# Vector-engine accumulation of the layer-1 tile sums: intermediate results kept in PSUM banks instead of SBUF, with the bank release points moved

A Trainium2 kernel in raw Bass, reviewed for correctness before it was run.

## The reference

~~~python
import numpy as np
import jax
import jax.numpy as jnp
def _softmax(x, axis=-1):
    return jax.nn.softmax(x, axis=axis)
def _gelu(x):
    return jax.nn.gelu(x, approximate=True)
def _silu(x):
    return jax.nn.silu(x)
def _sigmoid(x):
    return jax.nn.sigmoid(x)
def _layernorm(x, axis=-1, eps=1e-05):
    m = jnp.mean(x, axis=axis, keepdims=True)
    v = jnp.var(x, axis=axis, keepdims=True)
    return (x - m) / jnp.sqrt(v + eps)
def _scatter_add(tgt, idx, src, axis=0):
    return tgt.at[idx].add(src)
def _segment_sum(src, seg, n):
    return jax.ops.segment_sum(src, seg, n)
kernel_name = 'mk_dlrm_tower_d1_rec_r8_8ad175'
def setup_inputs(seed: int=0):
    np.random.seed(seed)
    _w = jnp.asarray
    def _rec_inputs():
        import jax
        import jax.numpy as jnp
        _tk = jax.random.key(seed)
        dense_ctx = jax.random.normal(jax.random.fold_in(_tk, 190), (1024, 16), jnp.float32)
        ids = jnp.stack([jax.random.randint(jax.random.fold_in(_tk, 200 + f), (1024,), 0, v, jnp.int32) for f, v in enumerate([12500, 125000, 125000, 1250, 1250, 1250, 1250, 1250, 12500, 125000, 12500, 12500, 1250, 1000, 1250, 12500, 12500, 125000, 125000, 125000, 1000, 1000, 125000, 1250, 125000, 1000, 12500, 125000, 125000, 125000, 125000, 1250, 1250, 1250, 1000, 1250, 1250, 125000, 125000])], axis=1)
        tbl_0 = 0.05 * jax.random.normal(jax.random.fold_in(_tk, 500 + 0), (12500, 16), jnp.float32)
        tbl_1 = 0.05 * jax.random.normal(jax.random.fold_in(_tk, 500 + 1), (125000, 16), jnp.float32)
        tbl_2 = 0.05 * jax.random.normal(jax.random.fold_in(_tk, 500 + 2), (125000, 16), jnp.float32)
        tbl_3 = 0.05 * jax.random.normal(jax.random.fold_in(_tk, 500 + 3), (1250, 16), jnp.float32)
        tbl_4 = 0.05 * jax.random.normal(jax.random.fold_in(_tk, 500 + 4), (1250, 16), jnp.float32)
        tbl_5 = 0.05 * jax.random.normal(jax.random.fold_in(_tk, 500 + 5), (1250, 16), jnp.float32)
        tbl_6 = 0.05 * jax.random.normal(jax.random.fold_in(_tk, 500 + 6), (1250, 16), jnp.float32)
        tbl_7 = 0.05 * jax.random.normal(jax.random.fold_in(_tk, 500 + 7), (1250, 16), jnp.float32)
        tbl_8 = 0.05 * jax.random.normal(jax.random.fold_in(_tk, 500 + 8), (12500, 16), jnp.float32)
        tbl_9 = 0.05 * jax.random.normal(jax.random.fold_in(_tk, 500 + 9), (125000, 16), jnp.float32)
        tbl_10 = 0.05 * jax.random.normal(jax.random.fold_in(_tk, 500 + 10), (12500, 16), jnp.float32)
        tbl_11 = 0.05 * jax.random.normal(jax.random.fold_in(_tk, 500 + 11), (12500, 16), jnp.float32)
        tbl_12 = 0.05 * jax.random.normal(jax.random.fold_in(_tk, 500 + 12), (1250, 16), jnp.float32)
        tbl_13 = 0.05 * jax.random.normal(jax.random.fold_in(_tk, 500 + 13), (1000, 16), jnp.float32)
        tbl_14 = 0.05 * jax.random.normal(jax.random.fold_in(_tk, 500 + 14), (1250, 16), jnp.float32)
        tbl_15 = 0.05 * jax.random.normal(jax.random.fold_in(_tk, 500 + 15), (12500, 16), jnp.float32)
        tbl_16 = 0.05 * jax.random.normal(jax.random.fold_in(_tk, 500 + 16), (12500, 16), jnp.float32)
        tbl_17 = 0.05 * jax.random.normal(jax.random.fold_in(_tk, 500 + 17), (125000, 16), jnp.float32)
        tbl_18 = 0.05 * jax.random.normal(jax.random.fold_in(_tk, 500 + 18), (125000, 16), jnp.float32)
        tbl_19 = 0.05 * jax.random.normal(jax.random.fold_in(_tk, 500 + 19), (125000, 16), jnp.float32)
        tbl_20 = 0.05 * jax.random.normal(jax.random.fold_in(_tk, 500 + 20), (1000, 16), jnp.float32)
        tbl_21 = 0.05 * jax.random.normal(jax.random.fold_in(_tk, 500 + 21), (1000, 16), jnp.float32)
        tbl_22 = 0.05 * jax.random.normal(jax.random.fold_in(_tk, 500 + 22), (125000, 16), jnp.float32)
        tbl_23 = 0.05 * jax.random.normal(jax.random.fold_in(_tk, 500 + 23), (1250, 16), jnp.float32)
        tbl_24 = 0.05 * jax.random.normal(jax.random.fold_in(_tk, 500 + 24), (125000, 16), jnp.float32)
        tbl_25 = 0.05 * jax.random.normal(jax.random.fold_in(_tk, 500 + 25), (1000, 16), jnp.float32)
        tbl_26 = 0.05 * jax.random.normal(jax.random.fold_in(_tk, 500 + 26), (12500, 16), jnp.float32)
        tbl_27 = 0.05 * jax.random.normal(jax.random.fold_in(_tk, 500 + 27), (125000, 16), jnp.float32)
        tbl_28 = 0.05 * jax.random.normal(jax.random.fold_in(_tk, 500 + 28), (125000, 16), jnp.float32)
        tbl_29 = 0.05 * jax.random.normal(jax.random.fold_in(_tk, 500 + 29), (125000, 16), jnp.float32)
        tbl_30 = 0.05 * jax.random.normal(jax.random.fold_in(_tk, 500 + 30), (125000, 16), jnp.float32)
        tbl_31 = 0.05 * jax.random.normal(jax.random.fold_in(_tk, 500 + 31), (1250, 16), jnp.float32)
        tbl_32 = 0.05 * jax.random.normal(jax.random.fold_in(_tk, 500 + 32), (1250, 16), jnp.float32)
        tbl_33 = 0.05 * jax.random.normal(jax.random.fold_in(_tk, 500 + 33), (1250, 16), jnp.float32)
        tbl_34 = 0.05 * jax.random.normal(jax.random.fold_in(_tk, 500 + 34), (1000, 16), jnp.float32)
        tbl_35 = 0.05 * jax.random.normal(jax.random.fold_in(_tk, 500 + 35), (1250, 16), jnp.float32)
        tbl_36 = 0.05 * jax.random.normal(jax.random.fold_in(_tk, 500 + 36), (1250, 16), jnp.float32)
        tbl_37 = 0.05 * jax.random.normal(jax.random.fold_in(_tk, 500 + 37), (125000, 16), jnp.float32)
        tbl_38 = 0.05 * jax.random.normal(jax.random.fold_in(_tk, 500 + 38), (125000, 16), jnp.float32)
        _rk = jax.random.fold_in(_tk, 7)
        W_top1 = 0.05 * jax.random.normal(jax.random.fold_in(_tk, 801), (400, 512), jnp.float32)
        W_top2 = 0.0441942 * jax.random.normal(jax.random.fold_in(_tk, 802), (512, 256), jnp.float32)
        W_top3 = 0.0625 * jax.random.normal(jax.random.fold_in(_tk, 803), (256, 1), jnp.float32)
        b_top1 = jnp.zeros((512,), jnp.float32)
        b_top2 = jnp.zeros((256,), jnp.float32)
        return (dense_ctx, ids, tbl_0, tbl_1, tbl_2, tbl_3, tbl_4, tbl_5, tbl_6, tbl_7, tbl_8, tbl_9, tbl_10, tbl_11, tbl_12, tbl_13, tbl_14, tbl_15, tbl_16, tbl_17, tbl_18, tbl_19, tbl_20, tbl_21, tbl_22, tbl_23, tbl_24, tbl_25, tbl_26, tbl_27, tbl_28, tbl_29, tbl_30, tbl_31, tbl_32, tbl_33, tbl_34, tbl_35, tbl_36, tbl_37, tbl_38, W_top1, b_top1, W_top2, b_top2, W_top3)
    dense_ctx, ids, tbl_0, tbl_1, tbl_2, tbl_3, tbl_4, tbl_5, tbl_6, tbl_7, tbl_8, tbl_9, tbl_10, tbl_11, tbl_12, tbl_13, tbl_14, tbl_15, tbl_16, tbl_17, tbl_18, tbl_19, tbl_20, tbl_21, tbl_22, tbl_23, tbl_24, tbl_25, tbl_26, tbl_27, tbl_28, tbl_29, tbl_30, tbl_31, tbl_32, tbl_33, tbl_34, tbl_35, tbl_36, tbl_37, tbl_38, W_top1, b_top1, W_top2, b_top2, W_top3 = _rec_inputs()
    def _L0_rec_setup():
        import jax, jax.numpy as jnp
        import numpy as np
        B, F0, D = (256, 39, 16)
        CROSS = [128, 128, 128]
        key = jax.random.key(seed)
        k0, k1, k2, k3 = jax.random.split(key, 4)
        inputs = jax.random.normal(k0, (B, F0, D), dtype=jnp.float32)
        f0 = jax.random.normal(k1, (F0 * F0, CROSS[0]), dtype=jnp.float32) * 0.05
        f1 = jax.random.normal(k2, (CROSS[0] * F0, CROSS[1]), dtype=jnp.float32) * 0.05
        f2 = jax.random.normal(k3, (CROSS[1] * F0, CROSS[2]), dtype=jnp.float32) * 0.05
        return {'inputs': inputs, 'f0': f0, 'f1': f1, 'f2': f2}
    _L0_rec_all = _L0_rec_setup()
    _L0_rec_in = {k: v for k, v in _L0_rec_all.items() if k in ('f0', 'f1', 'f2')}
    del _L0_rec_all
    return {'dense_ctx': dense_ctx, 'ids': ids, 'tbl_0': tbl_0, 'tbl_1': tbl_1, 'tbl_2': tbl_2, 'tbl_3': tbl_3, 'tbl_4': tbl_4, 'tbl_5': tbl_5, 'tbl_6': tbl_6, 'tbl_7': tbl_7, 'tbl_8': tbl_8, 'tbl_9': tbl_9, 'tbl_10': tbl_10, 'tbl_11': tbl_11, 'tbl_12': tbl_12, 'tbl_13': tbl_13, 'tbl_14': tbl_14, 'tbl_15': tbl_15, 'tbl_16': tbl_16, 'tbl_17': tbl_17, 'tbl_18': tbl_18, 'tbl_19': tbl_19, 'tbl_20': tbl_20, 'tbl_21': tbl_21, 'tbl_22': tbl_22, 'tbl_23': tbl_23, 'tbl_24': tbl_24, 'tbl_25': tbl_25, 'tbl_26': tbl_26, 'tbl_27': tbl_27, 'tbl_28': tbl_28, 'tbl_29': tbl_29, 'tbl_30': tbl_30, 'tbl_31': tbl_31, 'tbl_32': tbl_32, 'tbl_33': tbl_33, 'tbl_34': tbl_34, 'tbl_35': tbl_35, 'tbl_36': tbl_36, 'tbl_37': tbl_37, 'tbl_38': tbl_38, 'W_top1': W_top1, 'b_top1': b_top1, 'W_top2': W_top2, 'b_top2': b_top2, 'W_top3': W_top3, 'L0_rec_f0': _L0_rec_in['f0'], 'L0_rec_f1': _L0_rec_in['f1'], 'L0_rec_f2': _L0_rec_in['f2']}
def reference(dense_ctx, ids, tbl_0, tbl_1, tbl_2, tbl_3, tbl_4, tbl_5, tbl_6, tbl_7, tbl_8, tbl_9, tbl_10, tbl_11, tbl_12, tbl_13, tbl_14, tbl_15, tbl_16, tbl_17, tbl_18, tbl_19, tbl_20, tbl_21, tbl_22, tbl_23, tbl_24, tbl_25, tbl_26, tbl_27, tbl_28, tbl_29, tbl_30, tbl_31, tbl_32, tbl_33, tbl_34, tbl_35, tbl_36, tbl_37, tbl_38, W_top1, b_top1, W_top2, b_top2, W_top3, L0_rec_f0, L0_rec_f1, L0_rec_f2):
    import jax
    import jax.numpy as jnp
    def _L0_rec_ref(inputs, f0, f1, f2):
        import jax, jax.numpy as jnp
        import numpy as np
        B, F0, D = (256, 39, 16)
        CROSS = [128, 128, 128]
        filters = [f0, f1, f2]
        x0 = inputs
        xk = inputs
        outs = []
        for W in filters:
            b, f, d = x0.shape
            g = xk.shape[1]
            z = jnp.einsum('bfd,bgd->bfgd', x0, xk).reshape(b, f * g, d)
            cur = jnp.einsum('bpd,pm->bmd', z, W)
            outs.append(cur)
            xk = cur
        result = jnp.concatenate(outs, axis=1)
        return jnp.sum(result, axis=-1)
    e = jnp.stack([tbl_0[ids[:, 0]], tbl_1[ids[:, 1]], tbl_2[ids[:, 2]], tbl_3[ids[:, 3]], tbl_4[ids[:, 4]], tbl_5[ids[:, 5]], tbl_6[ids[:, 6]], tbl_7[ids[:, 7]], tbl_8[ids[:, 8]], tbl_9[ids[:, 9]], tbl_10[ids[:, 10]], tbl_11[ids[:, 11]], tbl_12[ids[:, 12]], tbl_13[ids[:, 13]], tbl_14[ids[:, 14]], tbl_15[ids[:, 15]], tbl_16[ids[:, 16]], tbl_17[ids[:, 17]], tbl_18[ids[:, 18]], tbl_19[ids[:, 19]], tbl_20[ids[:, 20]], tbl_21[ids[:, 21]], tbl_22[ids[:, 22]], tbl_23[ids[:, 23]], tbl_24[ids[:, 24]], tbl_25[ids[:, 25]], tbl_26[ids[:, 26]], tbl_27[ids[:, 27]], tbl_28[ids[:, 28]], tbl_29[ids[:, 29]], tbl_30[ids[:, 30]], tbl_31[ids[:, 31]], tbl_32[ids[:, 32]], tbl_33[ids[:, 33]], tbl_34[ids[:, 34]], tbl_35[ids[:, 35]], tbl_36[ids[:, 36]], tbl_37[ids[:, 37]], tbl_38[ids[:, 38]]], axis=1)
    z = _L0_rec_ref(e, L0_rec_f0, L0_rec_f1, L0_rec_f2)
    z = z.reshape(z.shape[0], -1)
    h = jnp.concatenate([z, dense_ctx], axis=1)
    h = jnp.maximum(h @ W_top1 + b_top1, 0.0)
    h = jnp.maximum(h @ W_top2 + b_top2, 0.0)
    y = h @ W_top3
    return y
_drawn_inputs = setup_inputs
def setup_inputs(seed=0):
    import zlib
    import numpy as np
    out = dict(_drawn_inputs(seed))
    spreads = {'b_top1': (0.0, 0.538), 'b_top2': (0.0, 0.1)}
    factors = {'tbl_0': 4.306,
     'tbl_1': 4.823,
     'tbl_2': 4.381,
     'tbl_3': 4.716,
     'tbl_4': 4.804,
     'tbl_5': 4.871,
     'tbl_6': 4.808,
     'tbl_7': 4.661,
     'tbl_8': 4.846,
     'tbl_9': 4.362,
     'tbl_10': 5.03,
     'tbl_11': 4.677,
     'tbl_12': 4.305,
     'tbl_13': 4.265,
     'tbl_14': 4.706,
     'tbl_15': 4.722,
     'tbl_16': 5.013,
     'tbl_17': 4.629,
     'tbl_18': 5.098,
     'tbl_19': 5.06,
     'tbl_20': 5.049,
     'tbl_21': 4.778,
     'tbl_22': 4.655,
     'tbl_23': 4.808,
     'tbl_24': 4.325,
     'tbl_25': 4.446,
     'tbl_26': 4.833,
     'tbl_27': 4.941,
     'tbl_28': 4.747,
     'tbl_29': 4.831,
     'tbl_30': 4.837,
     'tbl_31': 4.334,
     'tbl_32': 4.696,
     'tbl_33': 4.876,
     'tbl_34': 4.776,
     'tbl_35': 4.48,
     'tbl_36': 4.864,
     'tbl_37': 4.775,
     'tbl_38': 4.77,
     'L0_rec_f1': 4.963,
     'L0_rec_f2': 8.0}
    for name, (base, spread) in spreads.items():
        noise = np.random.default_rng([zlib.crc32(name.encode()), seed]).standard_normal(out[name].shape)
        drawn = base * np.exp(spread * noise) if base else spread * noise
        out[name] = jnp.asarray(drawn.astype(out[name].dtype))
    for name, factor in factors.items():
        out[name] = (out[name] * factor).astype(out[name].dtype)
    return out
~~~

## The kernel before

This version passed the check below.

~~~python
from contextlib import ExitStack
import concourse.bass as bass
from concourse import mybir
F32 = mybir.dt.float32
F32R = mybir.dt.float32r
I32 = mybir.dt.int32
ALU = mybir.AluOpType
ACT = mybir.ActivationFunctionType
AX = mybir.AxisListType
P = 128
B, NF, D = 1024, 39, 16
M = 128
BT = B // P
QG = 4
GB = P // QG
GN = GB * D
JT = GN // P
TB = P // D
TPB = QG * JT
NG = QG * BT
NT = TPB * BT
FC = NF + 1
SHIFTS = NF // 2 + 1
BLK = P // NF
K0 = -(-SHIFTS // BLK)
K0_ROWS = [NF * sum(k + K0 * j < SHIFTS for j in range(BLK)) for k in range(K0)]
SEL = BLK * NF
SEQ = SEL + K0 - 1
ROW_PARTS = [(0, NF), (NF, NF), (2 * NF, NF), (SEL, SEQ - SEL)]
RING = 3
CH = 10
CH_F = [range(4 * c, min(4 * c + 4, NF)) for c in range(CH)]
UNITS = CH // 2
UB = 3
SCALED_UNITS = (0, 2, 4)
SCALED = tuple(c for c in range(CH) if c // 2 in SCALED_UNITS)
NSC = len(SCALED)
SUM_SLOT = 3
R0, FUSE2, FUSE3, R1, JOIN, FUSE6, FUSE7, MERGE, R2 = 1, 2, 6, 10, 11, 12, 16, 20, 21
NST = 21
FREED = {0: R0, 1: R0, 2: FUSE2 + 3, 3: FUSE3 + 3, 4: R1, 5: R1, 6: FUSE6 + 3, 7: FUSE7 + 3, 8: R2, 9: R2}
SLOTS = JT * CH
AT_SUM = [12 + 3 * k for k in range(K0)]
AT_G = 5
AT_X = 2
AT_SCALARS = SLOTS - 1
L2_PARTS = 3
L2_F = NF // L2_PARTS
L2_SLICES = [range(0, 4), range(4, 7), range(7, 10), range(10, 13)]
EARLY = 16
FIRST_EARLY = 4
AHEAD = 10
def small_bank_uses():
    uses = [("scalars", 0), ("scalars", 1)]
    for g in range(NG):
        bt, q = divmod(g, QG)
        for j in range(JT):
            if q == 2 and bt + 1 < BT:
                uses.append(("x", bt + 1, j))
            if g or j:
                uses.append(("G", JT * g + j - 1))
            if j == JT - 1 and g + 2 < NG:
                uses.append(("scalars", g + 2))
    uses.append(("G", NT - 1))
    return {u: n for n, u in enumerate(uses)}
def sum_bank_uses():
    uses = [("sum", 0)]
    for g in range(NG):
        bt, q = divmod(g, QG)
        if q and bt:
            uses.append(("l2", bt - 1, q - 1))
        m = mlp_in_group(g)
        if m is not None:
            uses += [("mlp", m, i) for i in range(3)]
        if g + 1 < NG:
            uses.append(("sum", g + 1))
    uses.append(("l2", BT - 1, 0))
    return {u: n for n, u in enumerate(uses)}
def mlp_in_group(g):
    bt, q = divmod(g, QG)
    if q == 0 and bt >= 2:
        return bt - 2
    return BT - 2 if g == NG - 1 else None
def mlp_tile(g):
    return 0 if g % QG == 0 else 1
S_USE = small_bank_uses()
C_USE = sum_bank_uses()
X_BEFORE = {u: sum(v[0] == "x" and S_USE[v] < n for v in S_USE) for u, n in S_USE.items()}
S_BEFORE = {u: n - X_BEFORE[u] for u, n in S_USE.items()}
def gathers_in_tile(t):
    if t < TPB - AHEAD:
        n, tiles = NF - EARLY, TPB - AHEAD
        return 1, range(EARLY + n * t // tiles, EARLY + n * (t + 1) // tiles)
    step, u = divmod(t + AHEAD, TPB)
    u, tiles = u - 2, TPB - 2
    if step + 1 >= BT or u < 0:
        return None
    return step + 1, range(NF * u // tiles, NF * (u + 1) // tiles)
def build(nc, dense, ids, tables, w1, b1, w2, b2, w3, f0, f1, f2, out):
    ctx = ExitStack()
    with ctx:
        def sb(name, shape, dt=F32):
            return ctx.enter_context(nc.sbuf_tensor(name, shape, dt))
        def ps(name, cols=512):
            return ctx.enter_context(nc.psum_tensor(name, [P, cols], F32))
        def sem(name):
            return ctx.enter_context(nc.semaphore(name))
        f1_high = sb("f1_high", [P, NF, M], F32R)
        f1_low = sb("f1_low", [P, NF, M], F32R)
        f2_sb = sb("f2_sb", [P, NF, M])
        f0_sum = sb("f0_sum", [SEL, K0, M])
        w1_sb = sb("w1_sb", [P, 3, 512])
        w1_dense = sb("w1_dense", [D, 512])
        w2_sb = sb("w2_sb", [P, 4, 256])
        w3_sb = sb("w3_sb", [P, 2])
        b1_sb = sb("b1_sb", [P, 4])
        b2_sb = sb("b2_sb", [P, 2])
        ident = sb("ident", [P, P])
        block = sb("block", [P, TB])
        ids_sb = sb("ids_sb", [P, BT, NF], I32)
        rows = sb("rows", [P, NF * D])
        rows_seq = sb("rows_seq", [P, D, SEQ])
        x_seq = sb("x_seq", [SEQ, 2, P, D])
        base = sb("base", [SEL, 2, GN])
        shifted = sb("shifted", [SEL, K0 - 1, GN])
        pairs = sb("pairs", [SEL, RING, GN])
        cur0_high = sb("cur0_high", [P, 2, GN], F32R)
        cur0_low = sb("cur0_low", [P, 2, GN], F32R)
        x_col = sb("x_col", [P, QG, JT, FC])
        sum_a = sb("sum_a", [P, 2, M])
        sum_b = sb("sum_b", [P, 2, M])
        part = sb("part", [P, 2, M])
        cur1 = sb("cur1", [P, 2, M])
        x_block = sb("x_block", [P, 2, JT, TB * FC])
        G = sb("G", [P, 2 * FC * P])
        f1_raw = G[:, 0:NF * M]
        f0_mirror = G[0:SEL, FC * P:FC * P + K0 * M].rearrange("p (k m) -> p k m", m=M)
        dense_sb = G[:, FC * P + K0 * M:FC * P + K0 * M + BT * D].rearrange("p (t c) -> p t c", t=BT)
        z0, z2 = sb("z0", [P, 3 * P]), sb("z2", [P, P])
        z_dense = sb("z_dense", [D, B])
        h1 = sb("h1", [P, 4, P])
        h2 = sb("h2", [P, 2, P])
        y = sb("y", [1, B])
        Y = ps("Y", 2 * UB * 512)
        S = ps("S")
        C = ps("C")
        ids_in = sem("ids_in")
        gathered = sem("gathered")
        consts_made, block_ready, ones_set = sem("consts_made"), sem("block_ready"), sem("ones_set")
        mirror_zero, f0_in, f0_ready = sem("mirror_zero"), sem("f0_in"), sem("f0_ready")
        f1_in, f1_high_ready, f1_ready = [sem(f"f1_in{i}") for i in range(3)], sem("f1_high_ready"), sem("f1_ready")
        f2_in, dense_in, mlp_in = sem("f2_in"), sem("dense_in"), sem("mlp_in")
        dense_filled, dense_read = sem("dense_filled"), sem("dense_read")
        first_filled, first_read, rest_read = sem("first_filled"), sem("first_read"), sem("rest_read")
        first_rows, rows_taken, x_read = sem("first_rows"), sem("rows_taken"), sem("x_read")
        based = [sem("based_even"), sem("based_odd")]
        copied = [sem(f"copied{k}") for k in range(1, K0)]
        pool_copied = sem("pool_copied")
        first_pairs, pairs_ready = sem("first_pairs"), sem("pairs_ready")
        cur0_summed, cur0_high_ready, cur0_ready = sem("cur0_summed"), sem("cur0_high_ready"), sem("cur0_ready")
        c_read = sem("c_read")
        y_filled, scaled, acc_steps = sem("y_filled"), sem("scaled"), sem("acc_steps")
        s_filled, s_read, block_made = sem("s_filled"), sem("s_read"), sem("block_made")
        l2_filled = sem("l2_filled")
        m1_filled, m2_filled, m3_filled, y_ready = sem("m1_filled"), sem("m2_filled"), sem("m3_filled"), sem("y_ready")
        t1_filled, t1_read, t2_filled, t2_read, t3_filled = (
            sem("t1_filled"), sem("t1_read"), sem("t2_filled"), sem("t2_read"), sem("t3_filled"))
        y_out = sem("y_out")
        f1_cuts = [13, 26, 39]
        def f0_pieces():
            for k in range(K0):
                for p0 in range(0, K0_ROWS[k], NF):
                    a = [(f - K0 * (p0 // NF)) % NF for f in range(NF)]
                    b = [(f + k) % NF for f in range(NF)]
                    for mirror in (False, True)[:1 + (b != a)]:
                        src = [NF * v + u if mirror else NF * u + v for u, v in zip(a, b)]
                        cuts = [0] + [f for f in range(1, NF) if src[f] - src[f - 1] != NF + 1] + [NF]
                        for lo, hi in zip(cuts, cuts[1:]):
                            yield mirror, k, p0 + lo, hi - lo, src[lo], NF + 1
        pieces = list(f0_pieces())
        def load_f0(eng, mirrored):
            for mirror, k, p0, n, first, step in pieces:
                if mirror == mirrored:
                    dst = (f0_mirror if mirror else f0_sum)[p0:p0 + n, k, :]
                    eng.dma_start(dst, f0[first:first + step * (n - 1) + 1:step, :]).then_inc(f0_in, 16)
        def bank(t, c):
            b = 2 * ((UNITS * t + c // 2) % UB) + c % 2
            return Y[:, 512 * b:512 * (b + 1)]
        def unit(t, u):
            b = 2 * ((UNITS * t + u) % UB)
            return Y[:, 512 * b:512 * (b + 2)].rearrange("p (s m) -> p m s", m=M)
        def x_cols(bt, q):
            return x_seq[:, bt % 2, :, :].rearrange("p b d -> p (b d)")[:, GN * q:GN * (q + 1)]
        def g_half(bt):
            return G[:, (bt % 2) * (FC * P):(bt % 2 + 1) * (FC * P)].rearrange("p (f b) -> p f b", b=P)
        by_dim = rows[:].rearrange("p (f d) -> p d f", d=D)
        def row_part(lo, n):
            return rows_seq[:, :, lo:lo + n], by_dim[:, :, 0:n]
        def base_copy(eng, g, j):
            off = -K0 * j % NF
            eng.dma_start(base[j * NF:(j + 1) * NF, g % 2, :], x_cols(*divmod(g, QG))[off:off + NF, :])\
               .then_inc(based[g % 2], 16)
        POOL_COPIES = (5, 6)
        def shift_copy(eng, g, k):
            done = pool_copied if g == 0 and k in POOL_COPIES else copied[k - 1]
            cols = x_cols(*divmod(g, QG))
            r = K0_ROWS[k]
            eng.dma_start(shifted[0:r, k - 1, :], cols[k:k + r, :]).then_inc(done, 16)
        blk = ctx.enter_context(nc.Block())
        @blk.sync
        def _(sp):
            sp.dma_start(ids_sb[:], ids.rearrange("(t p) f -> p t f", p=P)).then_inc(ids_in, 16)
            load_f0(sp, False)
            sp.wait_ge(first_read, 4)
            for j in (0, 1):
                base_copy(sp, 0, j)
            for k in (2, 4):
                shift_copy(sp, 0, k)
            for g in range(1, NG):
                bt, q = divmod(g, QG)
                if bt == 0:
                    sp.wait_ge(rest_read, 4)
                elif q == 0:
                    sp.wait_ge(x_read, JT * bt)
                if g >= 3:
                    sp.wait_ge(pairs_ready, K0 * (g - 2))
                elif g == 2:
                    sp.wait_ge(first_pairs, K0)
                for j in range(BLK):
                    base_copy(sp, g, j)
                for k in range(1, K0):
                    if g >= 2:
                        sp.wait_ge(pairs_ready, K0 * (g - 2) + k + 1)
                    else:
                        sp.wait_ge(first_pairs, k + 1)
                    shift_copy(sp, g, k)
                if g == 1:
                    sp.dma_start(f2_sb[:], f2.rearrange("(f g) m -> g f m", g=M)).then_inc(f2_in, 16)
                    sp.dma_start(w1_sb[:], w1[0:3 * P, :].rearrange("(k p) n -> p k n", p=P)).then_inc(mlp_in, 16)
                    sp.dma_start(w1_dense[:], w1[3 * P:3 * P + D, :]).then_inc(mlp_in, 16)
                    sp.dma_start(w2_sb[:], w2.rearrange("(k p) n -> p k n", p=P)).then_inc(mlp_in, 16)
                    sp.dma_start(b1_sb[:], b1.rearrange("(m p) -> p m", p=P),
                                 allow_slow_non_contiguous=True).then_inc(mlp_in, 16)
                    sp.dma_start(b2_sb[:], b2.rearrange("(m p) -> p m", p=P),
                                 allow_slow_non_contiguous=True).then_inc(mlp_in, 16)
                    sp.dma_start(w3_sb[:], w3.rearrange("(k p) o -> p (k o)", p=P),
                                 allow_slow_non_contiguous=True).then_inc(mlp_in, 16)
            sp.wait_ge(c_read, C_USE["mlp", BT - 2, 2] + 1)
            sp.dma_start(out[0:B - P, :].rearrange("b o -> o b"), y[:, 0:B - P]).then_inc(y_out, 16)
            sp.wait_ge(y_ready, 1)
            sp.dma_start(out[B - P:B, :].rearrange("b o -> o b"), y[:, B - P:B]).then_inc(y_out, 16)
            sp.wait_ge(y_out, 32)
        @blk.gpsimd
        def _(pool):
            pool.memset(ident[:], 0.0).then_inc(consts_made, 1)
            pool.memset(block[:], 1.0).then_inc(consts_made, 1)
            pool.wait_ge(consts_made, 2)
            pool.affine_select(out=ident[:], in_=ident[:], compare_op=ALU.not_equal, fill=1.0, base=0,
                               pattern=[[-1, P]], channel_multiplier=1).then_inc(consts_made, 1)
            pool.affine_select(out=block[:], in_=block[:], compare_op=ALU.is_ge, fill=0.0, base=0,
                               pattern=[[-D, TB]], channel_multiplier=1).then_inc(block_ready, 1)
            pool.wait_ge(block_ready, 1)
            pool.affine_select(out=block[:], in_=block[:], compare_op=ALU.is_ge, fill=0.0, base=D - 1,
                               pattern=[[D, TB]], channel_multiplier=-1).then_inc(block_ready, 1)
            def gather(bt, fs):
                for f in fs:
                    pool.indirect_dma_start(
                        out=rows[:, f * D:(f + 1) * D], out_offset=None, in_=tables[f],
                        in_offset=bass.IndirectOffsetOnAxis(ap=ids_sb[:, bt, f:f + 1], axis=0),
                    ).then_inc(gathered, 16)
            def take_rows(bt, j):
                if j == 0:
                    pool.wait_ge(gathered, 16 * NF * (bt + 1))
                    if bt > 1:
                        pool.wait_ge(s_filled, S_USE["x", bt - 1, JT - 1] + 1)
                    else:
                        pool.wait_ge(first_filled, 4)
                lo, n = ROW_PARTS[j]
                pool.tensor_copy(*row_part(lo, n)).then_inc(rows_taken, 1)
            def spread(g):
                bt, q = divmod(g, QG)
                pool.wait_ge(s_read, S_BEFORE["scalars", g] + 1)
                if g >= 2:
                    pool.wait_ge(s_filled, S_USE["G", JT * (g - 1) - 1] + 1)
                for j in range(JT):
                    ins = pool.tensor_tensor(
                        x_block[:, q % 2, j, :].rearrange("p (b f) -> p b f", b=TB),
                        x_col[:, q, j, :].unsqueeze(1).broadcast_to([P, TB, FC]),
                        block[:].unsqueeze(2).broadcast_to([P, TB, FC]), ALU.mult)
                ins.then_inc(block_made, 1)
            def pair(g, k):
                z = K0 * g + k
                r = K0_ROWS[k]
                pool.wait_ge(cur0_summed, z - RING + 1)
                if k == 0:
                    pool.wait_ge(based[g % 2], 16 * BLK * (g // 2 + 1))
                    shift = x_cols(*divmod(g, QG))[0:r, :]
                else:
                    pool.wait_ge(copied[k - 1], 16 * (g if k in POOL_COPIES else g + 1))
                    shift = shifted[0:r, k - 1, :]
                pool.tensor_tensor(pairs[0:r, z % RING, :], shift, base[0:r, g % 2, :], ALU.mult)\
                    .then_inc(pairs_ready, 1)
            pool.wait_ge(ids_in, 16)
            gather(0, range(NF))
            pool.wait_ge(gathered, 16 * NF)
            pool.tensor_copy(*row_part(2 * NF, NF)).then_inc(first_rows, 1)
            pool.wait_ge(first_rows, 4)
            gather(1, range(FIRST_EARLY))
            pool.wait_ge(first_read, 4)
            for k in POOL_COPIES:
                shift_copy(pool, 0, k)
            gather(1, range(FIRST_EARLY, EARLY))
            pool.wait_ge(ones_set, 1)
            pool.wait_ge(block_ready, 2)
            spread(0)
            for g in range(NG):
                bt, q = divmod(g, QG)
                for j in range(JT):
                    t = JT * g + j
                    now = gathers_in_tile(t)
                    fs = list(now[1]) if now else []
                    if now and now[0] > 1 and now[1][0] == 0:
                        pool.wait_ge(rows_taken, len(ROW_PARTS) * (now[0] - 1))
                    if q == 1 and j >= 2 and bt + 1 < BT:
                        for part in ((0, 1), (2, 3))[j - 2]:
                            take_rows(bt + 1, part)
                    ks = ((0, 1, 2), (3, 4), (5, 6), ())[j] if g + 1 < NG else ()
                    for i in range(max(len(ks), len(fs))):
                        if i < len(ks):
                            pair(g + 1, ks[i])
                        if i < len(fs):
                            gather(now[0], fs[i:i + 1])
                    if j == JT - 1 and g + 1 < NG:
                        spread(g + 1)
        @blk.scalar
        def _(act):
            lo = 0
            for i, hi in enumerate(f1_cuts):
                act.dma_start(f1_raw[:, lo * M:hi * M].rearrange("p (f m) -> p f m", m=M),
                              f1.rearrange("(f g) m -> g f m", g=M)[:, lo:hi, :]).then_inc(f1_in[i], 16)
                lo = hi
            act.dma_start(dense_sb, dense.rearrange("(t p) c -> p t c", p=P)).then_inc(dense_in, 16)
            lo = 0
            for i, hi in enumerate(f1_cuts):
                act.wait_ge(f1_in[i], 16)
                act.activation(f1_high[:, lo:hi, :].rearrange("p f m -> p (f m)"), f1_raw[:, lo * M:hi * M],
                               ACT.Copy).then_inc(f1_high_ready, 1)
                lo = hi
            load_f0(act, True)
            for h in range(2):
                act.wait_ge(dense_filled, h + 1)
                act.activation(z_dense[:, h * 512:(h + 1) * 512], Y[0:D, (4 + h) * 512:(5 + h) * 512],
                               ACT.Copy).then_inc(dense_read, 1)
            act.wait_ge(gathered, 16 * NF)
            act.activation(*row_part(0, NF), ACT.Copy).then_inc(first_rows, 1)
            for i in (0, 2):
                act.wait_ge(first_filled, i + 1)
                act.activation(x_seq[:, 0, 0:GB, 4 * i:4 * i + 4],
                               Y[0:SEQ, 512 * i:512 * (i + 1)].rearrange("p (d b) -> p b d", d=4)[:, 0:GB, :],
                               ACT.Copy).then_inc(first_read, 1)
            act.wait_ge(first_read, 4)
            base_copy(act, 0, 2)
            for k in (1, 3):
                shift_copy(act, 0, k)
            for i in range(4):
                act.activation(x_seq[:, 0, GB:P, 4 * i:4 * i + 4],
                               Y[0:SEQ, 512 * i:512 * (i + 1)].rearrange("p (d b) -> p b d", d=4)[:, GB:P, :],
                               ACT.Copy).then_inc(rest_read, 1)
            def read_transposes(bt, i):
                act.wait_ge(s_filled, S_USE["x", bt, i] + 1)
                act.activation(x_seq[:, bt % 2, :, 4 * i:4 * i + 4],
                               S[0:SEQ, :].rearrange("p (d b) -> p b d", d=4), ACT.Copy).then_inc(x_read, 1)
            def read_scalars(g):
                act.wait_ge(s_filled, S_USE["scalars", g] + 1)
                act.activation(x_col[:, g % QG, :, 0:NF],
                               S[:, 0:JT * 2 * NF].rearrange("p (j f) -> p j f", j=JT)[:, :, 0:NF],
                               ACT.Copy).then_inc(s_read, 1)
            def split_cur0(g):
                act.wait_ge(cur0_summed, K0 * (g + 1))
                act.activation(cur0_high[:, g % 2, :], C[:], ACT.Copy).then_inc(cur0_high_ready, 1)
            def read_g(t):
                act.wait_ge(s_filled, S_USE["G", t] + 1)
                b0 = TB * (t % TPB)
                act.activation(g_half(t // TPB)[:, :, b0:b0 + TB],
                               S[:, 0:TB * FC].rearrange("p (b f) -> p f b", b=TB),
                               ACT.Copy).then_inc(s_read, 1)
            def scale_chunk(t, c):
                act.wait_ge(y_filled, CH * t + c + 1)
                where = bank(t, c)
                for i, f in enumerate(CH_F[c]):
                    ins = act.activation(where[:, i * M:(i + 1) * M], where[:, i * M:(i + 1) * M], ACT.Copy,
                                         scale=x_col[:, t // JT % QG, t % JT, f:f + 1])
                ins.then_inc(scaled, 1)
            def relu1(bt, n):
                act.wait_ge(m1_filled, n)
                for m in range(4):
                    ins = act.activation(h1[:, m, :], C[:, m * P:(m + 1) * P], ACT.Relu, bias=b1_sb[:, m:m + 1])
                ins.then_inc(c_read, 1)
            def relu2(bt, n):
                act.wait_ge(m2_filled, n)
                for m in range(2):
                    ins = act.activation(h2[:, m, :], C[:, m * P:(m + 1) * P], ACT.Relu, bias=b2_sb[:, m:m + 1])
                ins.then_inc(c_read, 1)
            def read_y(bt, n):
                act.wait_ge(m3_filled, n)
                act.activation(y[:, bt * P:(bt + 1) * P], C[0:1, 0:P], ACT.Copy).then_inc(c_read, 1)
            read_scalars(0)
            read_scalars(1)
            split_cur0(0)
            for g in range(NG):
                bt, q = divmod(g, QG)
                mlp = mlp_in_group(g)
                if mlp == 0:
                    act.wait_ge(mlp_in, 96)
                for j in range(JT):
                    t = JT * g + j
                    with_mlp = mlp is not None and j == mlp_tile(g)
                    for c in range(CH):
                        if c in SCALED:
                            scale_chunk(t, c)
                        if c == 1:
                            if q == 2 and bt + 1 < BT:
                                read_transposes(bt + 1, j)
                            if j == JT - 1 and g + 1 < NG:
                                split_cur0(g + 1)
                            if with_mlp:
                                relu1(mlp, mlp + 1)
                        if c == AT_G:
                            if t:
                                read_g(t - 1)
                            if with_mlp:
                                relu2(mlp, mlp + 1)
                    if with_mlp:
                        read_y(mlp, mlp + 1)
                    if j == JT - 1 and g + 2 < NG:
                        read_scalars(g + 2)
            read_g(NT - 1)
            for m in range(4):
                act.wait_ge(t1_filled, m + 1)
                act.activation(h1[:, m, :], Y[:, (2 + m) * 512:(2 + m) * 512 + P], ACT.Relu,
                               bias=b1_sb[:, m:m + 1]).then_inc(t1_read, 1)
            for m in range(2):
                act.wait_ge(t2_filled, m + 1)
                act.activation(h2[:, m, :], Y[:, m * 512:m * 512 + P], ACT.Relu,
                               bias=b2_sb[:, m:m + 1]).then_inc(t2_read, 1)
            act.wait_ge(t3_filled, 1)
            act.activation(y[:, B - P:B], S[0:1, 0:P], ACT.Copy).then_inc(y_ready, 1)
        @blk.vector
        def _(dve):
            dve.memset(f0_mirror[0:NF, 0, :], 0.0).then_inc(mirror_zero, 1)
            dve.memset(x_col[:, :, :, NF:FC], 1.0).then_inc(ones_set, 1)
            dve.wait_ge(f0_in, 16 * len(pieces))
            dve.wait_ge(mirror_zero, 1)
            n = K0 - 1
            dve.tensor_tensor(f0_sum[:, 0:n, :], f0_sum[:, 0:n, :], f0_mirror[:, 0:n, :], ALU.add).then_inc(f0_ready, 1)
            r = K0_ROWS[n]
            dve.tensor_tensor(f0_sum[0:r, n, :], f0_sum[0:r, n, :], f0_mirror[0:r, n, :], ALU.add).then_inc(f0_ready, 1)
            dve.wait_ge(gathered, 16 * NF)
            dve.tensor_copy(*row_part(NF, NF)).then_inc(first_rows, 1)
            dve.tensor_copy(*row_part(SEL, SEQ - SEL)).then_inc(first_rows, 1)
            for i in (1, 3):
                dve.wait_ge(first_filled, i + 1)
                dve.tensor_copy(x_seq[:, 0, 0:GB, 4 * i:4 * i + 4],
                                Y[0:SEQ, 512 * i:512 * (i + 1)].rearrange("p (d b) -> p b d", d=4)[:, 0:GB, :])\
                   .then_inc(first_read, 1)
            lo = 0
            for i, hi in enumerate(f1_cuts):
                dve.wait_ge(f1_high_ready, i + 1)
                dve.tensor_tensor(f1_low[:, lo:hi, :].rearrange("p f m -> p (f m)"), f1_raw[:, lo * M:hi * M],
                                  f1_high[:, lo:hi, :].rearrange("p f m -> p (f m)").bitcast(F32),
                                  ALU.subtract).then_inc(f1_ready, 1)
                lo = hi
            for k in range(K0):
                r = K0_ROWS[k]
                if k >= RING:
                    dve.wait_ge(cur0_summed, k - RING + 1)
                if k == 0:
                    dve.wait_ge(first_read, 4)
                    dve.wait_ge(based[0], 16 * BLK)
                    shift = x_cols(0, 0)[0:r, :]
                else:
                    if k in POOL_COPIES:
                        dve.wait_ge(pool_copied, 16 * len(POOL_COPIES))
                    else:
                        dve.wait_ge(copied[k - 1], 16)
                    shift = shifted[0:r, k - 1, :]
                dve.tensor_tensor(pairs[0:r, k % RING, :], shift, base[0:r, 0, :], ALU.mult).then_inc(first_pairs, 1)
            def split_cur0(g):
                dve.wait_ge(cur0_high_ready, g + 1)
                dve.tensor_tensor(cur0_low[:, g % 2, :], C[:], cur0_high[:, g % 2, :].bitcast(F32),
                                  ALU.subtract).then_inc(cur0_ready, 1)
                dve.tensor_reduce(z0[:, GB * g % (3 * P):GB * g % (3 * P) + GB],
                                  C[:].rearrange("p (b d) -> p b d", d=D), AX.X, ALU.add).then_inc(c_read, 1)
            def layer2_read(bt, part):
                z = z2[:]
                dve.wait_ge(l2_filled, L2_PARTS * bt + part + 1)
                if part == 0:
                    dve.tensor_copy(z, C[:, 0:P]).then_inc(c_read, 1)
                else:
                    dve.wait_ge(c_read, C_USE["l2", bt, part])
                    dve.tensor_tensor(z, C[:, 0:P], z, ALU.add).then_inc(c_read, 1)
            def fuse(t, c, first, starts):
                n0 = NST * t
                q, j = t // JT % QG, t % JT
                dve.wait_ge(y_filled, CH * t + c + 1)
                for i, f in enumerate(CH_F[c]):
                    acc = (sum_a, sum_b)[(i + starts) % 2][:, t % 2, :]
                    src = bank(t, c)[:, i * M:(i + 1) * M]
                    x = x_col[:, q, j, f:f + 1]
                    if c == 2 and i == 1:
                        dve.tensor_scalar(acc, src, x, None, ALU.mult).then_inc(acc_steps, 1)
                    else:
                        before = first + i - 2
                        if c == 2 and i == 0:
                            before = R0
                        if c == 6:
                            before = (FUSE3 + 3, JOIN)[i] if i < 2 else before
                        dve.wait_ge(acc_steps, n0 + before)
                        dve.scalar_tensor_tensor(acc, src, x, acc, ALU.mult, ALU.add).then_inc(acc_steps, 1)
            def tile(t, g, q, j):
                n0 = NST * t
                dve.wait_ge(scaled, NSC * t + 2)
                dve.tensor_reduce(sum_a[:, t % 2, :], unit(t, 0), AX.X, ALU.add).then_inc(acc_steps, 1)
                fuse(t, 2, FUSE2, 0)
                fuse(t, 3, FUSE3, 0)
                if j == 0 and q and g >= QG:
                    layer2_read(g // QG - 1, q - 1)
                if j == JT - 1 and g + 1 < NG:
                    split_cur0(g + 1)
                dve.wait_ge(scaled, NSC * t + 4)
                dve.tensor_reduce(part[:, t % 2, :], unit(t, 2), AX.X, ALU.add).then_inc(acc_steps, 1)
                dve.wait_ge(acc_steps, n0 + R1)
                dve.tensor_tensor(sum_a[:, t % 2, :], sum_a[:, t % 2, :], part[:, t % 2, :], ALU.add)\
                   .then_inc(acc_steps, 1)
                fuse(t, 6, FUSE6, 1)
                fuse(t, 7, FUSE7, 1)
                dve.wait_ge(scaled, NSC * t + 6)
                dve.wait_ge(acc_steps, n0 + FUSE7 + 3)
                dve.tensor_tensor(bank(t, 9)[:, SUM_SLOT * M:], sum_a[:, t % 2, :], sum_b[:, t % 2, :], ALU.add)\
                   .then_inc(acc_steps, 1)
                dve.wait_ge(acc_steps, n0 + MERGE)
                dve.tensor_reduce(cur1[:, t % 2, :], unit(t, 4), AX.X, ALU.add).then_inc(acc_steps, 1)
            split_cur0(0)
            for g in range(NG):
                for j in range(JT):
                    tile(JT * g + j, g, g % QG, j)
            dve.wait_ge(l2_filled, L2_PARTS * (BT - 1) + 1)
            dve.tensor_copy(z2[:], C[:, 0:P]).then_inc(c_read, 1)
        @blk.tensor
        def _(pe):
            pe.wait_ge(consts_made, 3)
            pe.wait_ge(dense_in, 16)
            for t in range(BT):
                ins = pe.matmul(Y[0:D, (4 + t // 4) * 512 + (t % 4) * P:(4 + t // 4) * 512 + (t % 4 + 1) * P],
                                dense_sb[:, t, :], ident[:], start=True, stop=True)
                if t % 4 == 3:
                    ins.then_inc(dense_filled, 1)
            def s_free(use):
                if S_BEFORE[use]:
                    pe.wait_ge(s_read, S_BEFORE[use])
                if X_BEFORE[use]:
                    pe.wait_ge(x_read, X_BEFORE[use])
            def transposes(bt, i):
                s_free(("x", bt, i))
                pe.wait_ge(rows_taken, len(ROW_PARTS) * bt)
                for n in range(4):
                    ins = pe.transpose(S[0:SEQ, n * P:(n + 1) * P], rows_seq[:, 4 * i + n, :], ident[:])
                ins.then_inc(s_filled, 1)
            def scalars(g):
                bt, q = divmod(g, QG)
                s_free(("scalars", g))
                if g == 0:
                    pe.wait_ge(first_read, 4)
                elif g < QG:
                    pe.wait_ge(rest_read, 4)
                else:
                    pe.wait_ge(x_read, JT * bt)
                for j in range(JT):
                    ins = pe.transpose(S[:, j * 2 * NF:(j + 1) * 2 * NF],
                                       x_cols(bt, q)[0:2 * NF, j * P:(j + 1) * P], ident[0:2 * NF, 0:2 * NF])
                ins.then_inc(s_filled, 1)
            def cur0_sum(g, k):
                z = K0 * g + k
                if k == 0 and g:
                    pe.wait_ge(c_read, C_USE["sum", g])
                if g:
                    pe.wait_ge(pairs_ready, z - K0 + 1)
                else:
                    pe.wait_ge(first_pairs, k + 1)
                r = K0_ROWS[k]
                pe.matmul(C[:], f0_sum[0:r, k, :], pairs[0:r, z % RING, :],
                          start=k == 0, stop=k == K0 - 1).then_inc(cur0_summed, 1)
            def g_product(t):
                s_free(("G", t))
                pe.wait_ge(acc_steps, NST * (t + 1))
                if t % JT == 0:
                    pe.wait_ge(block_made, t // JT + 1)
                pe.matmul(S[:, 0:TB * FC], cur1[:, t % 2, :], x_block[:, t // JT % 2, t % JT, :],
                          start=True, stop=True).then_inc(s_filled, 1)
            def layer2(bt, fs, first, end):
                half = g_half(bt)
                for f in fs:
                    ins = pe.matmul(C[:, 0:P], f2_sb[:, f, :], half[:, f, :], start=f == first, stop=f == end - 1)
                if fs[-1] == end - 1:
                    ins.then_inc(l2_filled, 1)
            def mlp1(bt, ms):
                cols = slice(P * bt, P * (bt + 1))
                for m in ms:
                    w = slice(m * P, (m + 1) * P)
                    pe.matmul(C[:, w], w1_dense[:, w], z_dense[:, cols], start=True, stop=False)
                    pe.matmul(C[:, w], w1_sb[:, 0, w], z0[:, P * (bt % 3):P * (bt % 3 + 1)], start=False, stop=False)
                    pe.matmul(C[:, w], w1_sb[:, 1, w], g_half(bt)[:, NF, :], start=False, stop=False)
                    ins = pe.matmul(C[:, w], w1_sb[:, 2, w], z2[:], start=False, stop=True)
                if ms[-1] == 3:
                    ins.then_inc(m1_filled, 1)
            def mlp2(bt):
                for m in range(2):
                    for k in range(4):
                        ins = pe.matmul(C[:, m * P:(m + 1) * P], w2_sb[:, k, m * P:(m + 1) * P], h1[:, k, :],
                                        start=k == 0, stop=k == 3)
                ins.then_inc(m2_filled, 1)
            def mlp3(bt):
                for k in range(2):
                    ins = pe.matmul(C[0:1, 0:P], w3_sb[:, k:k + 1], h2[:, k, :], start=k == 0, stop=k == 1)
                ins.then_inc(m3_filled, 1)
            def chunk(t, c):
                v = UNITS * t + c // 2 - UB
                if v >= 0 and (c % 2 == 0 or v % UNITS not in SCALED_UNITS):
                    pe.wait_ge(acc_steps, NST * (v // UNITS) + FREED[2 * (v % UNITS) + c % 2])
                g, j = divmod(t, JT)
                lo, hi = CH_F[c][0], CH_F[c][-1] + 1
                where = bank(t, c)[:, 0:M * (hi - lo)]
                wh = f1_high[:, lo:hi, :].rearrange("p f m -> p (f m)")
                wl = f1_low[:, lo:hi, :].rearrange("p f m -> p (f m)")
                ch = cur0_high[:, g % 2, j * P:(j + 1) * P]
                cl = cur0_low[:, g % 2, j * P:(j + 1) * P]
                pe.matmul(where, ch, wh, start=True, stop=False)
                pe.matmul(where, ch, wl, start=False, stop=False)
                pe.matmul(where, cl, wh, start=False, stop=True).then_inc(y_filled, 1)
            pe.wait_ge(first_rows, 4)
            for i in range(4):
                for n in range(4):
                    ins = pe.transpose(Y[0:SEQ, 512 * i + n * P:512 * i + (n + 1) * P], rows_seq[:, 4 * i + n, :], ident[:])
                ins.then_inc(first_filled, 1)
            scalars(0)
            pe.wait_ge(f0_ready, 2)
            for k in range(K0):
                cur0_sum(0, k)
            scalars(1)
            pe.wait_ge(f1_ready, len(f1_cuts))
            pe.wait_ge(dense_read, 2)
            pe.wait_ge(rest_read, 4)
            for g in range(NG):
                bt, q = divmod(g, QG)
                mlp = mlp_in_group(g)
                for s in range(SLOTS):
                    j, c = divmod(s, CH)
                    t = JT * g + j
                    if s == 0:
                        pe.wait_ge(cur0_ready, g + 1)
                        if g == QG + 1:
                            pe.wait_ge(f2_in, 16)
                        if mlp == 0:
                            pe.wait_ge(mlp_in, 96)
                    if q and bt and s < len(L2_SLICES):
                        if s == 0:
                            pe.wait_ge(s_read, S_BEFORE["G", TPB * bt - 1] + 1)
                            pe.wait_ge(c_read, C_USE["l2", bt - 1, q - 1])
                        layer2(bt - 1, [L2_F * (q - 1) + f for f in L2_SLICES[s]], L2_F * (q - 1), L2_F * q)
                    if mlp is not None and j == mlp_tile(g):
                        if c == 0:
                            pe.wait_ge(c_read, C_USE["mlp", mlp, 0])
                        if c < 2:
                            mlp1(mlp, (2 * c, 2 * c + 1))
                        if c == 5:
                            pe.wait_ge(c_read, C_USE["mlp", mlp, 1])
                            mlp2(mlp)
                        if c == 9:
                            pe.wait_ge(c_read, C_USE["mlp", mlp, 2])
                            mlp3(mlp)
                    if c == AT_X and q == 2 and bt + 1 < BT:
                        transposes(bt + 1, j)
                    if c == AT_G and t:
                        g_product(t - 1)
                    if s in AT_SUM and g + 1 < NG:
                        cur0_sum(g + 1, AT_SUM.index(s))
                    if s == AT_SCALARS and g + 2 < NG:
                        scalars(g + 2)
                    chunk(t, c)
            bt, t = BT - 1, NT - 1
            cols = slice(P * bt, P * (bt + 1))
            def tail1(m, w, z, start, stop):
                return pe.matmul(Y[:, (2 + m) * 512:(2 + m) * 512 + P], w[:, m * P:(m + 1) * P], z,
                                 start=start, stop=stop)
            pe.wait_ge(acc_steps, NST * t + R1)
            for m in range(2):
                tail1(m, w1_dense, z_dense[:, cols], True, False)
                tail1(m, w1_sb[:, 0, :], z0[:, P * (bt % 3):P * (bt % 3 + 1)], False, False)
            pe.wait_ge(acc_steps, NST * t + FUSE7 + 3)
            for m in range(2, 4):
                tail1(m, w1_dense, z_dense[:, cols], True, False)
                tail1(m, w1_sb[:, 0, :], z0[:, P * (bt % 3):P * (bt % 3 + 1)], False, False)
            g_product(t)
            pe.wait_ge(c_read, C_USE["l2", bt, 0])
            pe.wait_ge(s_read, S_BEFORE["G", t] + 1)
            layer2(bt, range(NF), 0, NF)
            for m in range(4):
                tail1(m, w1_sb[:, 1, :], g_half(bt)[:, NF, :], False, False)
            pe.wait_ge(c_read, C_USE["l2", bt, 0] + 1)
            for m in range(4):
                tail1(m, w1_sb[:, 2, :], z2[:], False, True).then_inc(t1_filled, 1)
            for m in range(2):
                for k in range(4):
                    if m == 0:
                        pe.wait_ge(t1_read, k + 1)
                    ins = pe.matmul(Y[:, m * 512:m * 512 + P], w2_sb[:, k, m * P:(m + 1) * P], h1[:, k, :],
                                    start=k == 0, stop=k == 3)
                ins.then_inc(t2_filled, 1)
            for k in range(2):
                pe.wait_ge(t2_read, k + 1)
                ins = pe.matmul(S[0:1, 0:P], w3_sb[:, k:k + 1], h2[:, k, :], start=k == 0, stop=k == 1)
            ins.then_inc(t3_filled, 1)
_INS = (["dense_ctx", "ids"] + [f"tbl_{i}" for i in range(39)]
        + ["W_top1", "b_top1", "W_top2", "b_top2", "W_top3", "L0_rec_f0", "L0_rec_f1", "L0_rec_f2"])
def kernel(**inputs):
    import numpy as _np
    import concourse.bacc as _bacc
    from concourse import mybir as _mybir
    from concourse.bass_utils import run_bass_kernel_spmd as _run
    nc = _bacc.Bacc("TRN2", target_bir_lowering=False, num_devices=1)
    arrays, args = {}, {}
    for name in _INS:
        a = _np.ascontiguousarray(inputs[name])
        arrays[f"in_{name}_dram"] = a
        args[name] = nc.dram_tensor(f"in_{name}_dram", a.shape, _mybir.dt.from_np(a.dtype), kind="ExternalInput").ap()
    out = nc.dram_tensor("out_0_dram", (B, 1), _mybir.dt.float32, kind="ExternalOutput").ap()
    build(nc, args["dense_ctx"], args["ids"], [args[f"tbl_{i}"] for i in range(39)],
          args["W_top1"], args["b_top1"], args["W_top2"], args["b_top2"], args["W_top3"],
          args["L0_rec_f0"], args["L0_rec_f1"], args["L0_rec_f2"], out)
    r = _run(nc, [arrays], core_ids=[0])
    return r.results[0]["out_0_dram"]
~~~

## The change

Each tile's layer-1 sum is folded on the Vector engine from scaled units and fused multiply-adds. This version drops the `part` SBUF buffer and reduces unit 2 into the already consumed first slot of chunk 3's bank. The last step of the `sum_b` chain also writes back over its own PSUM source, so JOIN and MERGE each take one PSUM and one SBUF input. `FREED` is moved to JOIN for chunk 3 and to MERGE for chunk 7, so that TensorE refills those banks only after the new reads.

~~~diff
--- before.py
+++ after.py
@@ -37,9 +37,10 @@
 NSC = len(SCALED)
 SUM_SLOT = 3
 R0, FUSE2, FUSE3, R1, JOIN, FUSE6, FUSE7, MERGE, R2 = 1, 2, 6, 10, 11, 12, 16, 20, 21
 NST = 21
-FREED = {0: R0, 1: R0, 2: FUSE2 + 3, 3: FUSE3 + 3, 4: R1, 5: R1, 6: FUSE6 + 3, 7: FUSE7 + 3, 8: R2, 9: R2}
+LAST_B = (7, 2)
+FREED = {0: R0, 1: R0, 2: FUSE2 + 3, 3: JOIN, 4: R1, 5: R1, 6: FUSE6 + 3, 7: MERGE, 8: R2, 9: R2}
 SLOTS = JT * CH
 AT_SUM = [12 + 3 * k for k in range(K0)]
 AT_G = 5
 AT_X = 2
@@ -128,9 +129,8 @@
         cur0_low = sb("cur0_low", [P, 2, GN], F32R)
         x_col = sb("x_col", [P, QG, JT, FC])
         sum_a = sb("sum_a", [P, 2, M])
         sum_b = sb("sum_b", [P, 2, M])
-        part = sb("part", [P, 2, M])
         cur1 = sb("cur1", [P, 2, M])
         x_block = sb("x_block", [P, 2, JT, TB * FC])
         G = sb("G", [P, 2 * FC * P])
         f1_raw = G[:, 0:NF * M]
@@ -515,9 +515,10 @@
                             before = R0
                         if c == 6:
                             before = (FUSE3 + 3, JOIN)[i] if i < 2 else before
                         dve.wait_ge(acc_steps, n0 + before)
-                        dve.scalar_tensor_tensor(acc, src, x, acc, ALU.mult, ALU.add).then_inc(acc_steps, 1)
+                        to = src if (c, i) == LAST_B else acc
+                        dve.scalar_tensor_tensor(to, src, x, acc, ALU.mult, ALU.add).then_inc(acc_steps, 1)
             def tile(t, g, q, j):
                 n0 = NST * t
                 dve.wait_ge(scaled, NSC * t + 2)
                 dve.tensor_reduce(sum_a[:, t % 2, :], unit(t, 0), AX.X, ALU.add).then_inc(acc_steps, 1)
@@ -527,18 +528,19 @@
                     layer2_read(g // QG - 1, q - 1)
                 if j == JT - 1 and g + 1 < NG:
                     split_cur0(g + 1)
                 dve.wait_ge(scaled, NSC * t + 4)
-                dve.tensor_reduce(part[:, t % 2, :], unit(t, 2), AX.X, ALU.add).then_inc(acc_steps, 1)
+                part = bank(t, 3)[:, 0:M]
+                dve.tensor_reduce(part, unit(t, 2), AX.X, ALU.add).then_inc(acc_steps, 1)
                 dve.wait_ge(acc_steps, n0 + R1)
-                dve.tensor_tensor(sum_a[:, t % 2, :], sum_a[:, t % 2, :], part[:, t % 2, :], ALU.add)\
-                   .then_inc(acc_steps, 1)
+                dve.tensor_tensor(sum_a[:, t % 2, :], part, sum_a[:, t % 2, :], ALU.add).then_inc(acc_steps, 1)
                 fuse(t, 6, FUSE6, 1)
                 fuse(t, 7, FUSE7, 1)
                 dve.wait_ge(scaled, NSC * t + 6)
                 dve.wait_ge(acc_steps, n0 + FUSE7 + 3)
-                dve.tensor_tensor(bank(t, 9)[:, SUM_SLOT * M:], sum_a[:, t % 2, :], sum_b[:, t % 2, :], ALU.add)\
-                   .then_inc(acc_steps, 1)
+                c, i = LAST_B
+                dve.tensor_tensor(bank(t, 9)[:, SUM_SLOT * M:], bank(t, c)[:, i * M:(i + 1) * M], sum_a[:, t % 2, :],
+                                  ALU.add).then_inc(acc_steps, 1)
                 dve.wait_ge(acc_steps, n0 + MERGE)
                 dve.tensor_reduce(cur1[:, t % 2, :], unit(t, 4), AX.X, ALU.add).then_inc(acc_steps, 1)
             split_cur0(0)
             for g in range(NG):
~~~

## The check

The check is the build for the chip, then a run in the instruction-level simulator with its race detector on. The run must end, and the outputs must be finite and agree with the reference within bounds. The ways it can end:

A. it passes
B. a data race: two accesses to the same memory (SBUF, PSUM or DRAM) that nothing orders, a PSUM bank conflict among them
C. a semaphore race: a wait that different increments can meet, or an increment or clear that is not ordered with a wait and can change what the wait sees
D. deadlock or hang: instructions wait on each other for ever, whether the build finds the cycle, the simulator stops, or the run times out
E. NaN or inf turns up in an output or on the way
F. wrong values: finite, but they differ from the reference by more than the check allows
G. a read of memory that was never written or still holds another tile's data, or an access out of bounds
H. the build refuses the kernel: no space, an operand or instruction that the hardware rules do not allow, or a check of the builder such as low-precision accumulation
I. the chip stops the program with an error

## The review, before the run

**Step counts.** Per tile, R0 is 1, FUSE2 2–5, FUSE3 6–9, R1 10, JOIN 11, FUSE6 12–15, FUSE7 16–19, MERGE 20 and R2 21. This still equals `NST = 21`. The change adds and removes no increment.

**LAST_B.** `fuse(t, 7, FUSE7, 1)` picks `(i + 1) % 2`, so i=2 is the last `sum_b` step (18) and i=3 is `sum_a` (19). MERGE waits on `n0 + FUSE7 + 3` = 19, so the result in `bank(t, 7)[:, 2M:3M]` and the final `sum_a` are both complete. The algebra is unchanged.

**`part` in `bank(t, 3)` slot 0.**
- Slot 0 is read at step 6. Step 8 waits for count 6, so R1's write follows that read.
- JOIN waits on R1.
- Unit 5t+1 shares banks with unit 5t+4, so the next TensorE writer is `chunk(t, 9)`. There v%5 is 1, the wait is not skipped, and `FREED[3] = JOIN` covers the read.

**`bank(t, 7)` in the steady state.** Unit 5t+3 is refilled by unit 1 of tile t+1. `chunk(t+1, 3)` waits `FREED[7] = MERGE`, which is correct.

**Deadlock.** MERGE(t) needs chunks 8 and 9 of tile t scaled, and those matmuls precede `chunk(t+1, 3)`. The existing R2 wait falls one chunk later, at `chunk(t+1, 4)`. JOIN(t) needs chunks 4 and 5, which come before `chunk(t, 9)`. ScalarE's C and S reads in between depend on earlier TensorE slots. No cycle was found.

**Operand rules.** JOIN, MERGE and the in-place step each have one PSUM tensor input. All PSUM writes are fp32. Chunk 9 has three fields, so slot 3 remains free for the merged sum.

**Tail after the loop.** This code bypasses `FREED` and carries its own literal waits.
- `NT = 128`, so the last tile is t=127 and UNITS·t = 635.
- Unit 2 is 637%3 = 1, banks 2 and 3.
- Unit 3 is 638%3 = 2, banks 4 and 5, so chunk 7 sits in Y bank 5.
- Units 1 and 4 are in banks 0 and 1.

`tail1` writes `Y[:, (2 + m) * 512:(2 + m) * 512 + P]`, so m=0,1 use banks 2 and 3. They wait for R1, which now writes its result into bank 1, so they are safe.

m=2,3 use banks 4 and 5 after `pe.wait_ge(acc_steps, NST * t + FUSE7 + 3)`. That was the last Vector read of unit 3 before the change. Now MERGE, step 20, also reads bank 5 at columns 256–383.

Both MERGE and the tail matmuls are released by count 19. MERGE additionally waits for `scaled`, which can only delay it. TensorE next waits on `acc_steps` inside `g_product(t)`, after the m=3 matmuls have been issued. Nothing therefore orders `tail1(3, w1_dense, ..., True, False)` against MERGE's read of bank 5.

The byte ranges differ: columns 0–127 are written and 256–383 are read. The bank and all four quadrants are the same, though. The Trainium skill's PSUM page says a TensorE write and a VectorE read of one bank and quadrant collide even at disjoint columns. It also says a start matmul clears the written bits of the whole bank. The required wait is `NST * t + MERGE`, the same move that `FREED[7]` received.

**Elsewhere the code keeps bank discipline.** Each tail m has its own bank. Banks 0 and 1 are rewritten only after `g_product(t)` has waited for R2. MERGE waits for all six scaled chunks before touching bank 9.

**Values.** If the detector compared only bytes, the result would be right: the start matmul clears bits, not data, and columns 256–383 are not overwritten.

**Least trusted place:** the tail wait on `FUSE7 + 3` before m=2,3.

A 0.22, B 0.70, C 0.01, D 0.02, E 0.01, F 0.01, G 0.01, H 0.01, I 0.01

Forecast: B

## The result

The version failed with a data race.

~~~text
PsumBankConflict: PSUM bank conflict (core 0): PE WRITE(Y) and the earlier DVE READ(Y) both use PSUM bank 5, partitions 0-31, and nothing orders them: the earlier instruction is DVE instruction #2790 and engine PE is only synchronized with DVE instructions through #2789. Two engines may not access one 2048-byte PSUM bank within the same 32-partition quadrant at the same time, reads included and whether or not their bytes overlap (here partitions 0-127 on DVE and 0-127 on PE): the bank is one single-ported RAM per partition and the hardware does not arbitrate. On trn2 the NEFF runs to completion and NRT reports TRAINIUM_NC_ERROR_TYPE_PSUM_COLLISION (NRT_EXEC_COMPLETED_WITH_ERR, code 1004), a colliding read can return corrupted data and a colliding Activation or DVE write is mostly dropped; measured for every pairing of a PE write, an Activation read or write and a DVE read or write in one block, clean across quadrants and across banks. Order the two with a semaphore wait, or put them on different banks. (neuron-cc's scheduler fences such pairs, in a pass concourse does not run; Tile serializes the accesses to each PSUM bank.)
Prior Instruction I-12863 : DVE TensorTensor wait:S[acc_steps]>=2686 out=[dt.float32@Y_set+896:[[3072, 128], [1, 128]]] in=[dt.float32@Y_set+2816:[[3072, 128], [1, 128]], dt.float32@sum_a_set+128:[[256, 128], [1, 128]]] op=AluOpType.add  update:S[acc_steps]++1
Current Instruction I-19619 :  PE Matmult out=[dt.float32@Y_set+2560:[[3072, 128], [1, 128]]] in=[dt.float32@z_dense_set+896:[[1024, 16], [1, 128]], dt.float32@w1_dense_set+384:[[512, 16], [1, 128]]] start_tensor_calc=True stop_tensor_calc=False tile_size=(32, 128) tile_position=(0, 0) 
~~~

## The repair

A later version passed the same check. Against the failing version:

~~~diff
--- before.py
+++ after.py
@@ -698,7 +698,7 @@
             for m in range(2):
                 tail1(m, w1_dense, z_dense[:, cols], True, False)
                 tail1(m, w1_sb[:, 0, :], z0[:, P * (bt % 3):P * (bt % 3 + 1)], False, False)
-            pe.wait_ge(acc_steps, NST * t + FUSE7 + 3)
+            pe.wait_ge(acc_steps, NST * t + MERGE)
             for m in range(2, 4):
                 tail1(m, w1_dense, z_dense[:, cols], True, False)
                 tail1(m, w1_sb[:, 0, :], z0[:, P * (bt % 3):P * (bt % 3 + 1)], False, False)
~~~

## Why

**The fault.** The change gives MERGE a new source in PSUM, and one later writer of that bank keeps its old release point. Before the change, MERGE added `sum_a` and `sum_b`, both in SBUF. It now reads `bank(t, c)[:, i * M:(i + 1) * M]` with `LAST_B = (7, 2)`, which is slot 2 of chunk 7's bank. Step 18 writes its accumulated value there through `to = src if (c, i) == LAST_B else acc`.

In the main loop the release moved along with the read. `FREED` now has `7: MERGE`, so `chunk` refills that bank only after step 20.

The tail does not use `FREED`. It has its own `pe.wait_ge(acc_steps, NST * t + FUSE7 + 3)`. Step 19 was the last Vector read of chunk 7's bank before the change, and it no longer is.

**The numbers.** The last tile is t = `NT - 1` = 127, and NST · t = 21 · 127 = 2667.
- FUSE7 + 3 = 19, so both the tail's wait and MERGE's wait are for 2686. The message prints `wait:S[acc_steps]>=2686` on the DVE instruction.
- Chunk 7 lies in unit 5 · 127 + 3 = 638, and 638 % 3 = 2. The unit therefore occupies banks 4 and 5, with chunk 7 in bank 5, which starts at element 2560 of Y.
- Slot 2 starts at 2560 + 256 = 2816, MERGE's printed first input (`Y_set+2816`). Its output, `Y_set+896`, is slot 3 of bank 1, where chunk 9 lies.
- `tail1(m, ...)` writes at (2 + m) · 512. For m = 3 that is 2560, the printed `Y_set+2560`. The operands `w1_dense_set+384` and `z_dense_set+896` are m = 3 and batch tile 7 as well.

One count releases both sides. TensorE is ordered after the step that brings `acc_steps` to 2686, which the message calls DVE instruction #2789. MERGE is #2790. TensorE's next wait on `acc_steps` is in `g_product(t)`, after the m = 3 matmuls in code order, so it comes too late.

The byte ranges do not overlap: columns 0–127 are written and 256–383 are read. The checker objects to use of the same bank in the same quadrants, and says so.

**The repair.** Its one changed line, `pe.wait_ge(acc_steps, NST * t + MERGE)`, raises the wait to 2687. Only MERGE's own increment brings the semaphore to that value, and DVE performs the steps in order. The m = 3 matmul is therefore ordered after the read of bank 5. This is a real ordering edge and cures the fault.

It cannot close a cycle. MERGE needs step 19 and the scaled chunks 8 and 9 of tile 127, whose matmuls precede the tail in TensorE's code. The repaired version passed.

The same line also holds back m = 2, which writes bank 4. That bank's last Vector read is step 15, so m = 2 did not need the later wait. Waiting for MERGE only before m = 3 should be enough (not run).

The wait on R1 before m = 0 and 1 needed no change. Those matmuls write banks 2 and 3, which R1 reads. R1's new output goes to slot 0 of chunk 3's bank: unit 636, 636 % 3 = 0, bank 1.

**Not settled.** The runs do not show whether the two accesses would overlap in time on hardware. Nor do they show what values the failing version would have produced, since the check stopped at the conflict.

## On a chip

Yes, if the two accesses overlap in time: the Trainium skill's PSUM page measures a TensorE write with a VectorE read of one bank and quadrant, disjoint columns included, as raising `PSUM_COLLISION` (status 1004) and mostly giving the reader wrong data. Here that reader is MERGE, whose sum goes into `cur1` of the last tile and from there into its output rows. The tool message says the same of the hardware, but no chip run is shown.

## The review in hindsight

The review was right and named the exact pair. The deciding step was to leave the loop and treat the tail separately: "This code bypasses `FREED` and carries its own literal waits." It then mapped units 636 to 639 of the last tile to banks and found chunk 7 in bank 5. It saw that "Both MERGE and the tail matmuls are released by count 19." It also checked that the next `acc_steps` wait sits after the m=3 matmuls.

It did not let the disjoint columns excuse the conflict, because it held the two accesses to the rule of bank and quadrant. Its proposed wait, `NST * t + MERGE`, is the line the later version carries. Its finding that R1's wait stays safe for m=0 and m=1 agrees with the repaired version passing with that wait unchanged.

## What to carry to other kernels

When an operand moves from SBUF into a PSUM bank, the last access to that bank may move too. List every access to the bank by another engine, reads included, and check the wait that orders it against the new access, including epilogue code that reuses the banks with literal waits outside the release table. Count the real bank numbers for the last trip, and compare by bank and 32-partition quadrant, because disjoint columns do not make a TensorE write and a VectorE read safe. Two engines released by the same semaphore value are not ordered with each other by that value.
